# A change to a kernel

A Trainium2 kernel in raw Bass. Each change is traced through the code before it is run; then its result is given, and at the end why.

## The inputs

From the reference program:

~~~python
kernel_name = 'mk_xattn_ffn_d1_seqx_r4_24dd10'
~~~

The reference program's inputs, by name, type and shape:

~~~text
x: float32 [4, 512, 512]
ctx_512: float32 [4, 512, 128]
L0_ffn_gate_w: float32 [8, 512]
L0_ffn_w1: float32 [8, 512, 352]
L0_ffn_w2: float32 [8, 352, 512]
L0_ffn_w3: float32 [8, 512, 352]
L0_ffn_sw1: float32 [512, 352]
L0_ffn_sw2: float32 [352, 512]
L0_ffn_sw3: float32 [512, 352]
~~~

## The kernel

This version passes the check below. Parts that the changes do not touch are left out, as marked.

~~~python
from contextlib import ExitStack
import concourse.bass as bass
from concourse import mybir
F32 = mybir.dt.float32
BF16 = mybir.dt.bfloat16
F16 = mybir.dt.float16
I32 = mybir.dt.int32
U32 = mybir.dt.uint32
ALU = mybir.AluOpType
ACT = mybir.ActivationFunctionType
AX = mybir.AxisListType
P = 128
LN_EPS = 1e-5
ROUTED_SCALE = 2.5
W_SCALE = 256.0
G_SCALE = 16.0
QH = 32
TOP_K = 2
def xattn_ffn_kernel(nc, x, ctx_in, gate_w, w1, w2, w3, sw1, sw2, sw3, out):
    B, S, D = x.shape
    C = ctx_in.shape[2]
    E, _, H = w1.shape
    HD = D // QH
    KV = C // HD
    G = QH // KV
    ST = S // P
    N = B * S
    NT = N // P
    DC = D // P
    XC = D + C
    BLK = XC // P
    HC = -(-H // P)
    HL = H - (HC - 1) * P
    RT = (N * TOP_K) // P + E
    TILES = NT + RT
    SLOTS = TILES * P
    ROW = D + 4
    NPART = 3
    QP = (0, 1, 2, 0, 1, 0)
    KP = (0, 0, 0, 1, 1, 2)
    KR = HD * len(QP)
    NSLOT = 4
    UN = KV
    LOADS = 16 * (len(QP) + len(KP) + 1)
    SCALE = float(HD) ** -0.5
    assert HD == 16 and ST == 4 and G == 4 and UN % NSLOT == 0 and KR == 96 and TILES % 2 == 0
    x_rows = x.rearrange("b s d -> (b s) d")
    ctx_rows = ctx_in.rearrange("b s d -> (b s) d")
    out_rows = out.rearrange("b s d -> (b s) d")
    parts_d = nc.dram_tensor("parts_scratch", (NPART, B, XC, S), BF16).ap()
    attn_d = nc.dram_tensor("attn_scratch", ((B + 1) * S, D), F32).ap()
    x1_d = nc.dram_tensor("x1_scratch", (N, D), F32).ap()
    xs_d = nc.dram_tensor("slots_in_scratch", (SLOTS, ROW), F32).ap()
    ys_d = nc.dram_tensor("slots_out_scratch", (SLOTS, D), F32).ap()
    with ExitStack() as whole:
        def sb(stack, name, shape, dt):
            return stack.enter_context(nc.sbuf_tensor(name, shape, dt))
        def pb(stack, name, shape, dt):
            return stack.enter_context(nc.psum_tensor(name, shape, dt))
        def sem(stack, name):
            return stack.enter_context(nc.semaphore(name))
        W13 = sb(whole, "W13", [P, E + 1, DC, 2, 2 * H], F16)
        W2 = sb(whole, "W2", [P, E + 1, HC, 2, D], F16)
        identf = sb(whole, "identf", [P, P], F32)
        with ExitStack() as st:
# ... lines 66 to 74 left out
            stage = sb(st, "stage", [P, NPART, BLK, S], BF16)
# ... lines 76 to 85 left out
            with nc.Block() as block:
                @block.sync
                def _(sp):
                    def load(b, t):
                        at = bass.ds(b * S + t * P, P)
                        sp.dma_start(xin[:, t, 0:D], x_rows[at, :]).then_inc(s_xin[t], 16)
                        sp.dma_start(xin[:, t, D:XC], ctx_rows[at, :]).then_inc(s_xin[t], 16)
                    def step(b, last):
                        if not last:
                            for t in range(ST):
                                sp.wait_ge(s_rest, ST * b + t + 1)
                                sp.wait_ge(s_part[0], ST * b + t + 1)
                                load(b + 1, t)
                        for a in range(NPART):
                            sp.wait_ge(s_evac[a], ST * b + ST)
                            sp.dma_start(parts_d[a, bass.ds(b, 1)].rearrange("o (k p) s -> p (o k) s", p=P),
                                         stage[:, a]).then_inc(s_stored, 16)
                    for t in range(ST):
                        load(0, t)
                    with sp.Fori(0, B - 1) as b:
                        step(b, False)
                    step(B - 1, True)
                    sp.wait_ge(s_stored, 16 * NPART * B)
                @block.gpsimd
                def _(pool):
                    nc.gpsimd.memset(identb[:], 0.0).then_inc(s_id, 1)
                    nc.gpsimd.memset(identf[:], 0.0).then_inc(s_id, 1)
                    pool.wait_ge(s_id, 2)
                    for m in (identb, identf):
                        nc.gpsimd.affine_select(out=m[:], in_=m[:], compare_op=ALU.not_equal, fill=1.0, base=0,
                                                pattern=[[-1, P]], channel_multiplier=1).then_inc(s_id, 1)
                @block.vector
                def _(dve):
                    with dve.Fori(0, B) as b:
                        def aggregate(t):
                            nc.vector.bn_aggr(mv[:, t], bst[:, t]).then_inc(s_mv, 1)
# ... lines 122 to 137 left out
                        def norm(t):
                            nc.vector.tensor_scalar(xin[:, t, 0:D], xin[:, t, 0:D], mv[:, t, 0:1], rstd[:, t:t + 1],
                                                    ALU.subtract, ALU.mult).then_inc(s_xn, 1)
# ... lines 141 to 144 left out
                        def third_part(t):
                            dve.wait_ge(s_part[1], ST * b + t + 1)
                            nc.vector.tensor_tensor(part[:, t % 2, 2], rest[:, t % 2], part[:, t % 2, 1],
                                                    ALU.subtract).then_inc(s_part[2], 1)
                        def evac(t):
                            dve.wait_ge(s_turned[1], ST * b + t + 1)
                            nc.vector.tensor_copy(stage[:, 1, :, t * P:(t + 1) * P], psT[NPART * (t % 2) + 1][:])\
                                .then_inc(s_evac[1], 1)
                        for t in range(ST + 2):
                            if t < ST:
# ... lines 155 to 157 left out
                                third_part(t - 1)
                            if 0 <= t - 2 < ST:
                                if t == 2:
                                    dve.wait_ge(s_stored, 16 * NPART * b)
                                evac(t - 2)
                @block.scalar
                def _(act):
                    with act.Fori(0, B) as b:
                        act.wait_ge(s_veps, 2 * b + 2)
                        nc.scalar.activation(sdev[:], veps[:], ACT.Sqrt).then_inc(s_sdev, 1)
                        def part0(t):
                            act.wait_ge(s_xn, ST * b + t + 1)
                            if t >= 2:
                                act.wait_ge(s_turned[0], ST * b + t - 1)
                            else:
                                act.wait_ge(s_turned[0], ST * b)
                            nc.scalar.activation(part[:, t % 2, 0], xin[:, t], ACT.Copy).then_inc(s_part[0], 1)
                        def part1(t):
                            act.wait_ge(s_rest, ST * b + t + 1)
                            nc.scalar.activation(part[:, t % 2, 1], rest[:, t % 2], ACT.Copy).then_inc(s_part[1], 1)
                        def evac(t, a):
                            act.wait_ge(s_turned[a], ST * b + t + 1)
                            nc.scalar.activation(stage[:, a, :, t * P:(t + 1) * P], psT[NPART * (t % 2) + a][:],
                                                 ACT.Copy).then_inc(s_evac[a], 1)
                        for t in range(ST + 1):
                            if t < ST:
                                part0(t)
                                part1(t)
                            if t >= 1:
                                if t == 1:
                                    act.wait_ge(s_stored, 16 * NPART * b)
                                evac(t - 1, 0)
                                evac(t - 1, 2)
                @block.tensor
                def _(pe):
                    pe.wait_ge(s_id, 4)
                    with pe.Fori(0, B) as b:
                        for t in range(ST):
                            for a in range(NPART):
                                pe.wait_ge(s_part[a], ST * b + t + 1)
                                if t >= 2:
                                    pe.wait_ge(s_evac[a], ST * b + t - 1)
                                else:
                                    pe.wait_ge(s_evac[a], ST * b)
                                for k in range(BLK):
                                    last = nc.tensor.transpose(psT[NPART * (t % 2) + a][:, k], part[:, t % 2, a, k * P:(k + 1) * P],
                                                               identb[:])
                                last.then_inc(s_turned[a], 1)
        with ExitStack() as st:
            qs = sb(st, "qs", [P, NSLOT, G, S], BF16)
            ks = sb(st, "ks", [P, NSLOT, S], BF16)
            va = sb(st, "va", [P, NSLOT, ST, 32], F32)
            pr = sb(st, "pr", [P, 2, G, S], F32)
            ot = sb(st, "ot", [P, S], F32)
            nmax = sb(st, "nmax", [P, 2, G * ST], F32)
# ... lines 213 to 215 left out
            wst = sb(st, "wst", [P, 2, DC * H], F32)
            w_scale = sb(st, "w_scale", [P, 1], F32)
            zrow = sb(st, "zrow", [P, ROW // 4], F32)
            psS = [pb(st, f"psS{i}", [P, 2, S], F32) for i in range(2)]
            psM = pb(st, "psM", [P, 2, S], F32)
            psO = pb(st, "psO", [P, S], F32)
            psX = pb(st, "psX", [P, ST, P], F32)
            s_init = sem(st, "b_init")
# ... lines 224 to 231 left out
            with nc.Block() as block:
                @block.sync
                def _(sp):
                    def load_unit(b, k):
                        n = k % NSLOT
                        b, k = b + k // UN, k % UN
                        for j, (qa, ka) in enumerate(zip(QP, KP)):
                            rows = slice(j * HD, (j + 1) * HD)
                            src = parts_d[qa, bass.ds(b, 1), k * G * HD:(k + 1) * G * HD, :]
                            sp.dma_start(qs[rows, n], src.rearrange("o (g d) s -> d (o g) s", g=G)).then_inc(s_load[n], 16)
                            src = parts_d[ka, bass.ds(b, 1), D + k * HD:D + (k + 1) * HD, :]
                            sp.dma_start(ks[rows, n], src.rearrange("o d s -> d (o s)")).then_inc(s_load[n], 16)
                        src = ctx_rows[bass.ds(b * S, S), k * HD:(k + 1) * HD]
                        sp.dma_start(va[:, n, :, 0:HD], src.rearrange("(t p) d -> p t d", p=P)).then_inc(s_load[n], 16)
                    def send_row(b, k):
                        n = k % NSLOT
                        sp.wait_ge(s_nrow, UN * b + k + 1)
                        sp.dma_start(qs[KR:KR + 1, n].rearrange("o g s -> o (g s)"), nrow[:, k % 2]).then_inc(s_row[n], 16)
                    def store(b, k):
                        kk = (k - 1) % UN
                        row0 = (b + (1 if k else 0)) * S
                        sp.wait_ge(s_out, UN * b + k + 1)
                        dst = attn_d[bass.ds(row0, S), kk * G * HD:(kk + 1) * G * HD]
                        sp.dma_start(dst.rearrange("(t p) c -> p t c", p=P), ob[:, k % 2]).then_inc(s_store[k % 2], 16)
                    def batch(b, last):
                        for k in range(UN):
                            if not last or k + 3 < UN:
                                sp.wait_ge(s_pv, 4 * (UN * b + k) + 2)
                                load_unit(b, k + 3)
                            store(b, k)
                            if not last or k + 1 < UN:
                                send_row(b, k + 1)
                    sp.wait_ge(s_init, 6)
                    for k in range(3):
                        load_unit(0, k)
                    send_row(0, 0)
                    with sp.Fori(0, B - 1) as b:
                        batch(b, False)
                    batch(B - 1, True)
                    store(B, 0)
                    sp.wait_ge(s_store[0], 16 * (UN * B // 2 + 1))
                    sp.wait_ge(s_store[1], 16 * (UN * B // 2))
                @block.tensor
                def _(pe):
                    def max_scores(b, k, j):
                        n, (t, g) = k % NSLOT, divmod(j, G)
                        u = UN * b + k
                        if j == 0:
                            pe.wait_ge(s_load[n], LOADS * (UN // NSLOT * b + k // NSLOT + 1))
                        if k >= 1 or j >= 2:
                            pe.wait_ge(s_nmax, 16 * u + j - 1)
                        nc.tensor.matmul(psM[:, j % 2], qs[0:KR, n, g, t * P:(t + 1) * P], ks[0:KR, n],
                                         start=True, stop=True).then_inc(s_mscore, 1)
                    def turn_max(b, k):
                        u = UN * b + k
                        pe.wait_ge(s_nmax, 16 * (u + 1))
                        if k >= 1:
                            pe.wait_ge(s_out, u)
                        nc.tensor.transpose(psX[0:G * ST, 0], nmax[:, k % 2], identf[:]).then_inc(s_nmaxT, 1)
                    def turn_out(b, k):
                        u = UN * b + k
                        pe.wait_ge(s_ocopy, u + 1)
                        pe.wait_ge(s_nrow, u + 1)
                        for t in range(ST):
                            last = nc.tensor.transpose(psX[:, t], ot[:, t * P:(t + 1) * P], identf[:])
                        last.then_inc(s_oT, 1)
                    def scores(b, k, t, h):
                        n, c = k % NSLOT, 2 * ST * (UN * b + k) + 2 * t + h
                        pe.wait_ge(s_exp, c + 1)
                        for g in range(2):
                            last = nc.tensor.matmul(psS[h][:, g], ks[0:KR + 1, n, t * P:(t + 1) * P],
                                                    qs[0:KR + 1, n, 2 * h + g], start=True, stop=True)
                        last.then_inc(s_score, 1)
                    def values(n, t):
                        for g in range(G):
                            last = nc.tensor.matmul(psO[32 * g:32 * g + 32], va[:, n, t], pr[:, t % 2, g],
                                                    start=(t == 0), stop=(t == ST - 1))
                        last.then_inc(s_pv, 1)
                    def batch(b, last):
                        for k in range(UN):
                            n = k % NSLOT
                            pe.wait_ge(s_row[n], 16 * (UN // NSLOT * b + k // NSLOT + 1))
                            for t in range(ST):
                                for h in range(2):
                                    scores(b, k, t, h)
                                    if not last or k + 2 < UN:
                                        for j in range(2):
                                            max_scores(b, k + 2, 4 * t + 2 * h + j)
                                if t == 0:
                                    pe.wait_ge(s_exp, 2 * ST * (UN * b + k) + 2)
                                    values((k - 1) % NSLOT, ST - 1)
                                    continue
                                if t == 1:
                                    turn_out(b, k)
                                pe.wait_ge(s_exp, 2 * ST * (UN * b + k) + 2 * t + 2)
                                values(n, t - 1)
                                if t == 2 and (not last or k + 1 < UN):
                                    turn_max(b, k + 1)
                    pe.wait_ge(s_init, 6)
                    values(NSLOT - 1, 0)
                    for j in range(G * ST):
                        max_scores(0, 0, j)
                    turn_max(0, 0)
                    for j in range(G * ST):
                        max_scores(0, 1, j)
                    with pe.Fori(0, B - 1) as b:
                        batch(b, False)
                    batch(B - 1, True)
                    pe.wait_ge(s_exp, 2 * ST * UN * B + 2)
                    values((UN - 1) % NSLOT, ST - 1)
                    pe.wait_ge(s_ocopy, UN * B + 1)
                    pe.wait_ge(s_out, UN * B)
                    for t in range(ST):
                        tail = nc.tensor.transpose(psX[:, t], ot[:, t * P:(t + 1) * P], identf[:])
                    tail.then_inc(s_oT, 1)
                @block.vector
                def _(dve):
                    def maximum(b, k, j):
                        u = UN * b + k
                        t, g = divmod(j, G)
                        if j == 0 and k >= 2:
                            dve.wait_ge(s_nmaxT, u - 1)
                        dve.wait_ge(s_mscore, 16 * u + j + 1)
                        nc.vector.tensor_reduce(nmax[:, k % 2, g * ST + t:g * ST + t + 1], psM[:, j % 2], AX.X, ALU.max,
                                                negate=True).then_inc(s_nmax, 1)
                    def row(b, k):
                        u = UN * b + k
                        dve.wait_ge(s_nmaxT, u + 1)
                        if k >= 2:
                            m = k - 2
                            dve.wait_ge(s_row[m % NSLOT], 16 * (UN // NSLOT * b + m // NSLOT + 1))
                        nc.vector.tensor_copy(nrow[:, k % 2], psX[0:G * ST, 0]).then_inc(s_nrow, 1)
                    def normalise(b, k):
                        u = UN * b + k
                        dve.wait_ge(s_oT, u + 1)
                        o = psX[:].rearrange("p t (g c) -> p t g c", g=G)
                        nc.vector.reciprocal(rec[:], o[:, :, :, HD]).then_inc(s_rec, 1)
                        dve.wait_ge(s_rec, u + 1)
                        dve.wait_ge(s_store[k % 2], 16 * (UN // 2 * b + k // 2))
                        nc.vector.tensor_tensor(ob[:, k % 2].rearrange("p t (g d) -> p t g d", g=G), o[:, :, :, 0:HD],
                                                rec[:].unsqueeze(3).to_broadcast([P, ST, G, HD]),
                                                ALU.mult).then_inc(s_out, 1)
                    def batch(b, last):
                        for k in range(UN):
                            ahead = not last or k + 2 < UN
                            for j in range(8):
                                if ahead:
                                    maximum(b, k + 2, j)
                            normalise(b, k)
                            for j in range(8, 12):
                                if ahead:
                                    maximum(b, k + 2, j)
                            if not last or k + 1 < UN:
                                row(b, k + 1)
                            for j in range(12, 16):
                                if ahead:
                                    maximum(b, k + 2, j)
                    nc.vector.memset(ks[KR:KR + 1], 1.0).then_inc(s_init, 1)
                    nc.vector.memset(va[:], 0.0).then_inc(s_init, 1)
                    nc.vector.memset(pr[:], 1.0).then_inc(s_init, 1)
                    dve.wait_ge(s_init, 3)
                    nc.vector.memset(va[:, :, :, HD:HD + 1], 1.0).then_inc(s_init, 3)
                    for j in range(G * ST):
                        maximum(0, 0, j)
                    row(0, 0)
                    for j in range(G * ST):
                        maximum(0, 1, j)
                    with dve.Fori(0, B - 1) as b:
                        batch(b, False)
                    batch(B - 1, True)
                    normalise(B, 0)
                @block.scalar
                def _(act):
                    def exps(b, k, t, h):
                        u = UN * b + k
                        act.wait_ge(s_score, 2 * ST * u + 2 * t + h + 1)
                        act.wait_ge(s_pv, ST * u + t + 1)
                        nc.scalar.activation(pr[:, t % 2, 2 * h:2 * h + 2], psS[h][:], ACT.Exp, scale=SCALE)\
                            .then_inc(s_exp, 1)
                    def copy_out(b, k):
                        u = UN * b + k
                        act.wait_ge(s_pv, ST * u + 2)
                        act.wait_ge(s_oT, u)
                        nc.scalar.activation(ot[:], psO[:], ACT.Copy).then_inc(s_ocopy, 1)
                    def batch(b):
                        for k in range(UN):
                            for t in range(ST):
                                for h in range(2):
                                    exps(b, k, t, h)
                                if t == 0:
                                    copy_out(b, k)
                    nc.scalar.activation(rec[:], identf[:, 0:ST * G].rearrange("p (t g) -> p t g", g=G), ACT.Copy).then_inc(s_exp, 2)
                    with act.Fori(0, B) as b:
                        batch(b)
                    copy_out(B, 0)
                @block.gpsimd
                def _(pool):
# ... lines 429 to 432 left out
                    for c in range(4):
                        pool.dma_start(xs_d[NT * P:SLOTS, c * ROW // 4:(c + 1) * ROW // 4].rearrange("(t p) c -> p t c", p=P),
                                       zrow[:].unsqueeze(1).to_broadcast([P, RT, ROW // 4])).then_inc(s_zd, 16)
                    def split(i, src, hi, lo):
                        c = w_scale[0:src.shape[0]]
                        if len(src.shape) == 3:
                            c = c.unsqueeze(2)
                        c = c.to_broadcast(list(src.shape))
                        nc.gpsimd.tensor_tensor(hi, src, c, ALU.mult).then_inc(s_whi, 1)
                        nc.gpsimd.tensor_tensor(src, src, c, ALU.mult).then_inc(s_wsc, 1)
                        pool.wait_ge(s_whi, i + 1)
                        pool.wait_ge(s_wsc, i + 1)
                        nc.gpsimd.tensor_tensor(lo, src, hi, ALU.subtract).then_inc(s_wlo, 1)
                    def expert(e, w1e, w3e, w2e, slot):
                        full = (HC - 1) * P
                        for half, w in enumerate((w1e, w3e)):
                            pool.wait_ge(s_zero, 3)
                            pool.wait_ge(s_wlo, 4 * e)
                            src = wst[:, half].rearrange("p (c h) -> p c h", h=H)
                            pool.dma_start(src, w.rearrange("(c p) h -> p c h", p=P)).then_inc(s_w[half], 16)
                        for half in range(2):
                            pool.wait_ge(s_w[half], 32 * e + 16)
# ... lines 455 to 466 left out
                        split(4 * e + 3, wst[0:HL, 1:2, 0:D], fold(W2[0:HL, slot, HC - 1:HC, 0]),
                              fold(W2[0:HL, slot, HC - 1:HC, 1]))
                    def fold(ap):
                        return ap.squeeze(1) if len(ap.shape) == 4 else ap
                    expert(0, sw1, sw3, sw2, E)
# ... lines 472 to 476 left out
        with ExitStack() as st_cd:
            slot_i = sb(st_cd, "slot_i", [P, TOP_K, NT], I32)
            tile_e = sb(st_cd, "tile_e", [P, TILES], I32)
            with ExitStack() as st:
# ... lines 481 to 496 left out
                before = sb(st, "before", [P, P], F32)
# ... lines 498 to 524 left out
                with nc.Block() as block:
                    @block.sync
                    def _(sp):
                        sp.dma_start(gw[:], gate_w).then_inc(s_gw, 16)
                        sp.dma_start(xr[:, :, 0:D], x_rows.rearrange("(t p) d -> p t d", p=P)).then_inc(s_lx, 16)
                        for t in range(NT):
                            if t >= 2:
                                sp.wait_ge(s_x1, t - 1)
                            sp.dma_start(ld[:, t % 2], attn_d[S + t * P:S + (t + 1) * P]).then_inc(s_la[t % 2], 16)
                        sp.wait_ge(s_x1, NT)
                        sp.dma_start(x1_d.rearrange("(t p) d -> p t d", p=P), xr[:, :, 0:D]).then_inc(s_x1d, 16)
                        sp.wait_ge(s_xn, NT)
                        sp.wait_ge(s_shw, 1)
                        sp.dma_start(xs_d[0:N].rearrange("(t p) d -> p t d", p=P), xr[:]).then_inc(s_shd, 16)
                        sp.wait_ge(s_shd, 16)
                    @block.gpsimd
                    def _(pool):
                        nc.gpsimd.iota(iota_e[:], [[0, NT], [1, E]], base=0, channel_multiplier=0,
                                       allow_small_or_imprecise_dtypes=True).then_inc(s_cst, 1)
                        nc.gpsimd.iota(iota_t[:], [[P, RT]], base=0, channel_multiplier=0,
                                       allow_small_or_imprecise_dtypes=True).then_inc(s_cst, 1)
                        nc.gpsimd.memset(ones[:], 1.0).then_inc(s_cst, 1)
                        pool.wait_ge(s_cst, 3)
                        nc.gpsimd.affine_select(out=before[:], in_=ones[:], compare_op=ALU.is_gt, fill=0.0, base=0,
                                                pattern=[[1, P]], channel_multiplier=-1).then_inc(s_cst, 1)
                        for k in range(TOP_K):
                            pool.wait_ge(s_ready if k == 0 else s_w2nd, 1)
                            for t in range(NT):
                                nc.gpsimd.indirect_dma_start(
                                    out=xs_d, out_offset=bass.IndirectOffsetOnAxis(ap=slot_i[:, k, t:t + 1], axis=0),
                                    in_=xr[:, t], in_offset=None).then_inc(s_sent, 16)
                            pool.wait_ge(s_sent, 16 * NT * (k + 1))
                    @block.scalar
                    def _(act):
                        act.wait_ge(s_veps, 1)
                        nc.scalar.activation(sdev[:], veps[:], ACT.Sqrt).then_inc(s_sdev, 1)
                        for t in range(NT):
                            act.wait_ge(s_xTp, t + 1)
                            if t >= 2:
                                act.wait_ge(s_log, t - 1)
                            nc.scalar.activation(xT[:, t % 2], psT[t % 2][:], ACT.Copy).then_inc(s_xT, 1)
                        act.wait_ge(s_log, NT)
                        nc.scalar.activation(sc[:], psL[:], ACT.Sigmoid).then_inc(s_sc, 1)
# ... lines 568 to 693 left out
                    def _(sp):
                        def load(i, j):
                            sp.dma_start(xt[:, j], xs_d[bass.ds(i * P, P), :]).then_inc(s_xt[j], 16)
                        def store(i, j):
                            sp.wait_ge(s_yo, i + 1)
                            sp.dma_start(ys_d[bass.ds(i * P, P), :], yo[:, j]).then_inc(s_yst[j], 16)
                        load(0, 0)
                        load(1, 1)
                        with sp.Fori(0, TILES // 2 - 1) as m:
                            for j in range(2):
                                sp.wait_ge(s_xT, 2 * m + j + 1)
                                sp.wait_ge(s_wt, 2 * m + j + 1)
                                load(2 * m + j + 2, j)
                                store(2 * m + j, j)
                        for j in range(2):
                            store(TILES - 2 + j, j)
                        for j in range(2):
                            sp.wait_ge(s_yst[j], 16 * (TILES // 2))
# ... lines 712 to 791 left out
                        def silu(i, j):
                            act.wait_ge(s_hu, i + 1)
                            nc.scalar.activation(sg[:, j], psH[:, 0:H], ACT.Silu, scale=1.0 / W_SCALE).then_inc(s_sg, 1)
# ... lines 795 to 856 left out
            with ExitStack() as st:
                NB = 3
# ... lines 859 to 867 left out
                    def _(sp):
                        def load(t):
                            n = t % NB
                            if t >= NB:
                                sp.wait_ge(s_o[n], 16 * (t // NB))
                            sp.dma_start(xb[:, n], x1_d[t * P:(t + 1) * P]).then_inc(s_in[n], 16)
                            sp.dma_start(yb[:, n], ys_d[t * P:(t + 1) * P]).then_inc(s_in[n], 16)
                        for t in range(NT):
                            load(t)
                            if t >= 2:
                                sp.wait_ge(s_c, t - 1)
                                sp.dma_start(out_rows[(t - 2) * P:(t - 1) * P], xb[:, (t - 2) % NB]).then_inc(s_o[(t - 2) % NB], 16)
                        for t in range(NT - 2, NT):
                            sp.wait_ge(s_c, t + 1)
                            sp.dma_start(out_rows[t * P:(t + 1) * P], xb[:, t % NB]).then_inc(s_o[t % NB], 16)
                        for n in range(NB):
                            sp.wait_ge(s_o[n], 16 * len(range(n, NT, NB)))
                    @block.gpsimd
                    def _(pool):
                        for t in range(NT):
                            n = t % NB
                            if t >= NB:
                                pool.wait_ge(s_c, t - NB + 1)
                            for k in range(TOP_K):
                                nc.gpsimd.indirect_dma_start(
                                    out=rb[:, n, k], out_offset=None, in_=ys_d,
                                    in_offset=bass.IndirectOffsetOnAxis(ap=slot_i[:, k, t:t + 1], axis=0)).then_inc(s_g[n], 16)
                    @block.vector
                    def _(dve):
                        for t in range(NT):
                            n = t % NB
                            dve.wait_ge(s_in[n], 32 * (t // NB + 1))
                            nc.vector.tensor_tensor(xb[:, n], xb[:, n], yb[:, n], ALU.add).then_inc(s_a, 1)
                            dve.wait_ge(s_g[n], 32 * (t // NB + 1))
                            nc.vector.tensor_tensor(rb[:, n, 0], rb[:, n, 0], rb[:, n, 1], ALU.add).then_inc(s_b, 1)
                            dve.wait_ge(s_a, t + 1)
                            dve.wait_ge(s_b, t + 1)
                            nc.vector.tensor_tensor(xb[:, n], xb[:, n], rb[:, n, 0], ALU.add).then_inc(s_c, 1)
_INS = ["x", "ctx_512", "L0_ffn_gate_w", "L0_ffn_w1", "L0_ffn_w2", "L0_ffn_w3", "L0_ffn_sw1", "L0_ffn_sw2", "L0_ffn_sw3"]
def kernel(**inputs):
# ... lines 908 to 913 left out
    for name in _INS:
        a = _np.ascontiguousarray(inputs[name])
        arrays[f"in_{name}_dram"] = a
        args.append(nc.dram_tensor(f"in_{name}_dram", a.shape, _mybir.dt.from_np(a.dtype), kind="ExternalInput").ap())
    shape = inputs["x"].shape
    o = nc.dram_tensor("out_0_dram", tuple(shape), _mybir.dt.float32, kind="ExternalOutput").ap()
# ... lines 920 to 923 left out
~~~

## The check

Each version is built for the chip and then run in the instruction-level simulator with its race detector on. The run must end, and the outputs must be finite and agree with the reference within bounds. A version can fail by a data race, a semaphore race, a deadlock, NaN or inf, wrong values, a read of memory that it has not written, or a refusal by the build. The simulator fills memory that was never written with NaN and refuses most reads of bytes that still belong to an earlier tile. The race detector takes semaphore waits and drains, with what follows from them, as order. Queue order serves between TensorE's matmuls and transposes, except in the row-tile case below; on another engine it does not order a compute instruction's write after an earlier compute instruction's read, whatever the distance. It also counts as data races, when nothing orders them, two engines on one PSUM bank and 32-partition quadrant, reads included; two matmuls from different row tiles of one tiling mode into one bank and quadrant; and two Pool instructions in which different Q7 cores both read or both write the same 16 partitions, the cores being counted from each operand's start partition. A wait on an engine's compute instruction covers its earlier compute instructions. Most reads of SBUF or PSUM bytes last written under another tensor's name are refused, padding included.

## Change 1, to the kernel above

~~~diff
--- before.py
+++ after.py
@@ -36,18 +36,20 @@
     SLOTS = TILES * P
     ROW = D + 4
     NPART = 3
-    QP = (0, 1, 2, 0, 1, 0)
-    KP = (0, 0, 0, 1, 1, 2)
-    KR = HD * len(QP)
+    PAIRS = ((0, 0), (1, 0), (2, 0), (0, 1), (1, 1), (0, 2))
+    NP = len(PAIRS)
+    KR = HD * NP
     NSLOT = 4
     UN = KV
-    LOADS = 16 * (len(QP) + len(KP) + 1)
+    STORES = 16 * 2 * NP
+    LOADS = 16 * 3
     SCALE = float(HD) ** -0.5
     assert HD == 16 and ST == 4 and G == 4 and UN % NSLOT == 0 and KR == 96 and TILES % 2 == 0
     x_rows = x.rearrange("b s d -> (b s) d")
     ctx_rows = ctx_in.rearrange("b s d -> (b s) d")
     out_rows = out.rearrange("b s d -> (b s) d")
-    parts_d = nc.dram_tensor("parts_scratch", (NPART, B, XC, S), BF16).ap()
+    q_d = nc.dram_tensor("q_scratch", (B, D * NP, S), BF16).ap()
+    k_d = nc.dram_tensor("k_scratch", (B, C * NP, S), BF16).ap()
     attn_d = nc.dram_tensor("attn_scratch", ((B + 1) * S, D), F32).ap()
     x1_d = nc.dram_tensor("x1_scratch", (N, D), F32).ap()
     xs_d = nc.dram_tensor("slots_in_scratch", (SLOTS, ROW), F32).ap()
@@ -90,6 +92,7 @@
                         at = bass.ds(b * S + t * P, P)
                         sp.dma_start(xin[:, t, 0:D], x_rows[at, :]).then_inc(s_xin[t], 16)
                         sp.dma_start(xin[:, t, D:XC], ctx_rows[at, :]).then_inc(s_xin[t], 16)
+                    sp.sem_inc(s_stored, 1)
                     def step(b, last):
                         if not last:
                             for t in range(ST):
@@ -97,15 +100,20 @@
                                 sp.wait_ge(s_part[0], ST * b + t + 1)
                                 load(b + 1, t)
                         for a in range(NPART):
-                            sp.wait_ge(s_evac[a], ST * b + ST)
-                            sp.dma_start(parts_d[a, bass.ds(b, 1)].rearrange("o (k p) s -> p (o k) s", p=P),
-                                         stage[:, a]).then_inc(s_stored, 16)
+                            sp.wait_ge(s_evac[a], ST * b + ST + 2)
+                            for j, (qa, ka) in enumerate(PAIRS):
+                                if qa == a:
+                                    dst = q_d[bass.ds(b, 1)].rearrange("o (k p j) s -> p (o k) j s", p=P, j=NP)[:, :, j]
+                                    sp.dma_start(dst, stage[:, a, 0:DC]).then_inc(s_stored, 16)
+                                if ka == a:
+                                    dst = k_d[bass.ds(b, 1)].rearrange("o (p j) s -> p o j s", j=NP)[:, :, j]
+                                    sp.dma_start(dst, stage[:, a, DC:BLK]).then_inc(s_stored, 16)
                     for t in range(ST):
                         load(0, t)
                     with sp.Fori(0, B - 1) as b:
                         step(b, False)
                     step(B - 1, True)
-                    sp.wait_ge(s_stored, 16 * NPART * B)
+                    sp.wait_ge(s_stored, STORES * B + 1)
                 @block.gpsimd
                 def _(pool):
                     nc.gpsimd.memset(identb[:], 0.0).then_inc(s_id, 1)
@@ -147,7 +155,7 @@
                             nc.vector.tensor_tensor(part[:, t % 2, 2], rest[:, t % 2], part[:, t % 2, 1],
                                                     ALU.subtract).then_inc(s_part[2], 1)
                         def evac(t):
-                            dve.wait_ge(s_turned[1], ST * b + t + 1)
+                            dve.wait_ge(s_turned[1], ST * b + t + 3)
                             nc.vector.tensor_copy(stage[:, 1, :, t * P:(t + 1) * P], psT[NPART * (t % 2) + 1][:])\
                                 .then_inc(s_evac[1], 1)
                         for t in range(ST + 2):
@@ -158,7 +166,7 @@
                                 third_part(t - 1)
                             if 0 <= t - 2 < ST:
                                 if t == 2:
-                                    dve.wait_ge(s_stored, 16 * NPART * b)
+                                    dve.wait_ge(s_stored, STORES * b + 1)
                                 evac(t - 2)
                 @block.scalar
                 def _(act):
@@ -167,16 +175,13 @@
                         nc.scalar.activation(sdev[:], veps[:], ACT.Sqrt).then_inc(s_sdev, 1)
                         def part0(t):
                             act.wait_ge(s_xn, ST * b + t + 1)
-                            if t >= 2:
-                                act.wait_ge(s_turned[0], ST * b + t - 1)
-                            else:
-                                act.wait_ge(s_turned[0], ST * b)
+                            act.wait_ge(s_turned[0], ST * b + t + 1)
                             nc.scalar.activation(part[:, t % 2, 0], xin[:, t], ACT.Copy).then_inc(s_part[0], 1)
                         def part1(t):
                             act.wait_ge(s_rest, ST * b + t + 1)
                             nc.scalar.activation(part[:, t % 2, 1], rest[:, t % 2], ACT.Copy).then_inc(s_part[1], 1)
                         def evac(t, a):
-                            act.wait_ge(s_turned[a], ST * b + t + 1)
+                            act.wait_ge(s_turned[a], ST * b + t + 3)
                             nc.scalar.activation(stage[:, a, :, t * P:(t + 1) * P], psT[NPART * (t % 2) + a][:],
                                                  ACT.Copy).then_inc(s_evac[a], 1)
                         for t in range(ST + 1):
@@ -185,20 +190,20 @@
                                 part1(t)
                             if t >= 1:
                                 if t == 1:
-                                    act.wait_ge(s_stored, 16 * NPART * b)
+                                    act.wait_ge(s_stored, STORES * b + 1)
                                 evac(t - 1, 0)
                                 evac(t - 1, 2)
                 @block.tensor
                 def _(pe):
+                    for a in range(NPART):
+                        pe.sem_inc(s_turned[a], 2)
+                        pe.sem_inc(s_evac[a], 2)
                     pe.wait_ge(s_id, 4)
                     with pe.Fori(0, B) as b:
                         for t in range(ST):
                             for a in range(NPART):
                                 pe.wait_ge(s_part[a], ST * b + t + 1)
-                                if t >= 2:
-                                    pe.wait_ge(s_evac[a], ST * b + t - 1)
-                                else:
-                                    pe.wait_ge(s_evac[a], ST * b)
+                                pe.wait_ge(s_evac[a], ST * b + t + 1)
                                 for k in range(BLK):
                                     last = nc.tensor.transpose(psT[NPART * (t % 2) + a][:, k], part[:, t % 2, a, k * P:(k + 1) * P],
                                                                identb[:])
@@ -216,8 +221,8 @@
             wst = sb(st, "wst", [P, 2, DC * H], F32)
             w_scale = sb(st, "w_scale", [P, 1], F32)
             zrow = sb(st, "zrow", [P, ROW // 4], F32)
-            psS = [pb(st, f"psS{i}", [P, 2, S], F32) for i in range(2)]
-            psM = pb(st, "psM", [P, 2, S], F32)
+            psS = [pb(st, f"psS{i}", [P, S], F32) for i in range(2)]
+            psM = pb(st, "psM", [P, 2, 2, S], F32)
             psO = pb(st, "psO", [P, S], F32)
             psX = pb(st, "psX", [P, ST, P], F32)
             s_init = sem(st, "b_init")
@@ -235,12 +240,10 @@
                     def load_unit(b, k):
                         n = k % NSLOT
                         b, k = b + k // UN, k % UN
-                        for j, (qa, ka) in enumerate(zip(QP, KP)):
-                            rows = slice(j * HD, (j + 1) * HD)
-                            src = parts_d[qa, bass.ds(b, 1), k * G * HD:(k + 1) * G * HD, :]
-                            sp.dma_start(qs[rows, n], src.rearrange("o (g d) s -> d (o g) s", g=G)).then_inc(s_load[n], 16)
-                            src = parts_d[ka, bass.ds(b, 1), D + k * HD:D + (k + 1) * HD, :]
-                            sp.dma_start(ks[rows, n], src.rearrange("o d s -> d (o s)")).then_inc(s_load[n], 16)
+                        src = q_d[bass.ds(b, 1), k * G * KR:(k + 1) * G * KR, :]
+                        sp.dma_start(qs[0:KR, n], src.rearrange("o (g r) s -> r (o g) s", g=G)).then_inc(s_load[n], 16)
+                        src = k_d[bass.ds(b, 1), k * KR:(k + 1) * KR, :]
+                        sp.dma_start(ks[0:KR, n], src.rearrange("o r s -> r (o s)")).then_inc(s_load[n], 16)
                         src = ctx_rows[bass.ds(b * S, S), k * HD:(k + 1) * HD]
                         sp.dma_start(va[:, n, :, 0:HD], src.rearrange("(t p) d -> p t d", p=P)).then_inc(s_load[n], 16)
                     def send_row(b, k):
@@ -250,17 +253,19 @@
                     def store(b, k):
                         kk = (k - 1) % UN
                         row0 = (b + (1 if k else 0)) * S
-                        sp.wait_ge(s_out, UN * b + k + 1)
+                        sp.wait_ge(s_out, UN * b + k + 2)
                         dst = attn_d[bass.ds(row0, S), kk * G * HD:(kk + 1) * G * HD]
                         sp.dma_start(dst.rearrange("(t p) c -> p t c", p=P), ob[:, k % 2]).then_inc(s_store[k % 2], 16)
                     def batch(b, last):
                         for k in range(UN):
+                            if not last or k + 1 < UN:
+                                send_row(b, k + 1)
                             if not last or k + 3 < UN:
                                 sp.wait_ge(s_pv, 4 * (UN * b + k) + 2)
                                 load_unit(b, k + 3)
                             store(b, k)
-                            if not last or k + 1 < UN:
-                                send_row(b, k + 1)
+                    for n in range(2):
+                        sp.sem_inc(s_store[n], 1)
                     sp.wait_ge(s_init, 6)
                     for k in range(3):
                         load_unit(0, k)
@@ -269,8 +274,8 @@
                         batch(b, False)
                     batch(B - 1, True)
                     store(B, 0)
-                    sp.wait_ge(s_store[0], 16 * (UN * B // 2 + 1))
-                    sp.wait_ge(s_store[1], 16 * (UN * B // 2))
+                    sp.wait_ge(s_store[0], 16 * (UN * B // 2 + 1) + 1)
+                    sp.wait_ge(s_store[1], 16 * (UN * B // 2) + 1)
                 @block.tensor
                 def _(pe):
                     def max_scores(b, k, j):
@@ -278,30 +283,33 @@
                         u = UN * b + k
                         if j == 0:
                             pe.wait_ge(s_load[n], LOADS * (UN // NSLOT * b + k // NSLOT + 1))
-                        if k >= 1 or j >= 2:
-                            pe.wait_ge(s_nmax, 16 * u + j - 1)
-                        nc.tensor.matmul(psM[:, j % 2], qs[0:KR, n, g, t * P:(t + 1) * P], ks[0:KR, n],
-                                         start=True, stop=True).then_inc(s_mscore, 1)
+                        if j % 2 == 0 and (k >= 1 or j >= 4):
+                            pe.wait_ge(s_nmax, 8 * u + j // 2 - 1)
+                        mm = nc.tensor.matmul(psM[:, j // 2 % 2, j % 2], qs[0:KR, n, g, t * P:(t + 1) * P], ks[0:KR, n],
+                                              start=True, stop=True)
+                        if j % 2:
+                            mm.then_inc(s_mscore, 1)
                     def turn_max(b, k):
                         u = UN * b + k
-                        pe.wait_ge(s_nmax, 16 * (u + 1))
+                        pe.wait_ge(s_nmax, 8 * (u + 1))
                         if k >= 1:
                             pe.wait_ge(s_out, u)
                         nc.tensor.transpose(psX[0:G * ST, 0], nmax[:, k % 2], identf[:]).then_inc(s_nmaxT, 1)
-                    def turn_out(b, k):
+                    def turn_out(b, k, row):
                         u = UN * b + k
                         pe.wait_ge(s_ocopy, u + 1)
-                        pe.wait_ge(s_nrow, u + 1)
+                        if row:
+                            pe.wait_ge(s_nrow, u + 2)
+                        else:
+                            pe.wait_ge(s_out, u + 1)
                         for t in range(ST):
                             last = nc.tensor.transpose(psX[:, t], ot[:, t * P:(t + 1) * P], identf[:])
                         last.then_inc(s_oT, 1)
-                    def scores(b, k, t, h):
-                        n, c = k % NSLOT, 2 * ST * (UN * b + k) + 2 * t + h
-                        pe.wait_ge(s_exp, c + 1)
-                        for g in range(2):
-                            last = nc.tensor.matmul(psS[h][:, g], ks[0:KR + 1, n, t * P:(t + 1) * P],
-                                                    qs[0:KR + 1, n, 2 * h + g], start=True, stop=True)
-                        last.then_inc(s_score, 1)
+                    def scores(b, k, t, g):
+                        n = k % NSLOT
+                        pe.wait_ge(s_exp, ST * G * (UN * b + k) + G * t + g + 1)
+                        nc.tensor.matmul(psS[g % 2][:], ks[0:KR + 1, n, t * P:(t + 1) * P], qs[0:KR + 1, n, g],
+                                         start=True, stop=True).then_inc(s_score, 1)
                     def values(n, t):
                         for g in range(G):
                             last = nc.tensor.matmul(psO[32 * g:32 * g + 32], va[:, n, t], pr[:, t % 2, g],
@@ -311,23 +319,28 @@
                         for k in range(UN):
                             n = k % NSLOT
                             pe.wait_ge(s_row[n], 16 * (UN // NSLOT * b + k // NSLOT + 1))
+                            more = not last or k + 1 < UN
                             for t in range(ST):
-                                for h in range(2):
-                                    scores(b, k, t, h)
-                                    if not last or k + 2 < UN:
-                                        for j in range(2):
-                                            max_scores(b, k + 2, 4 * t + 2 * h + j)
+                                scores(b, k, t, 0)
+                                scores(b, k, t, 1)
+                                pe.wait_ge(s_exp, ST * G * (UN * b + k) + G * t + 2)
                                 if t == 0:
-                                    pe.wait_ge(s_exp, 2 * ST * (UN * b + k) + 2)
                                     values((k - 1) % NSLOT, ST - 1)
-                                    continue
-                                if t == 1:
-                                    turn_out(b, k)
-                                pe.wait_ge(s_exp, 2 * ST * (UN * b + k) + 2 * t + 2)
-                                values(n, t - 1)
-                                if t == 2 and (not last or k + 1 < UN):
+                                else:
+                                    if t == 1:
+                                        pe.wait_ge(s_ocopy, UN * b + k + 1)
+                                    values(n, t - 1)
+                                scores(b, k, t, 2)
+                                scores(b, k, t, 3)
+                                if not last or k + 2 < UN:
+                                    for g in range(G):
+                                        max_scores(b, k + 2, G * t + g)
+                                if t == 0 and more:
                                     turn_max(b, k + 1)
+                                if t == 2:
+                                    turn_out(b, k, more)
                     pe.wait_ge(s_init, 6)
+                    pe.sem_inc(s_oT, 1)
                     values(NSLOT - 1, 0)
                     for j in range(G * ST):
                         max_scores(0, 0, j)
@@ -337,23 +350,19 @@
                     with pe.Fori(0, B - 1) as b:
                         batch(b, False)
                     batch(B - 1, True)
-                    pe.wait_ge(s_exp, 2 * ST * UN * B + 2)
+                    pe.wait_ge(s_exp, ST * G * UN * B + 2)
                     values((UN - 1) % NSLOT, ST - 1)
-                    pe.wait_ge(s_ocopy, UN * B + 1)
-                    pe.wait_ge(s_out, UN * B)
-                    for t in range(ST):
-                        tail = nc.tensor.transpose(psX[:, t], ot[:, t * P:(t + 1) * P], identf[:])
-                    tail.then_inc(s_oT, 1)
+                    turn_out(B, 0, False)
                 @block.vector
                 def _(dve):
-                    def maximum(b, k, j):
+                    def maximum(b, k, i):
                         u = UN * b + k
-                        t, g = divmod(j, G)
-                        if j == 0 and k >= 2:
+                        t, g = i // 2, i % 2 * 2
+                        if i == 0 and k >= 2:
                             dve.wait_ge(s_nmaxT, u - 1)
-                        dve.wait_ge(s_mscore, 16 * u + j + 1)
-                        nc.vector.tensor_reduce(nmax[:, k % 2, g * ST + t:g * ST + t + 1], psM[:, j % 2], AX.X, ALU.max,
-                                                negate=True).then_inc(s_nmax, 1)
+                        dve.wait_ge(s_mscore, 8 * u + i + 1)
+                        to = nmax[:, k % 2].rearrange("p (g t) -> p g t", t=ST)[:, g:g + 2, t]
+                        nc.vector.tensor_reduce(to, psM[:, i % 2], AX.X, ALU.max, negate=True).then_inc(s_nmax, 1)
                     def row(b, k):
                         u = UN * b + k
                         dve.wait_ge(s_nmaxT, u + 1)
@@ -363,61 +372,57 @@
                         nc.vector.tensor_copy(nrow[:, k % 2], psX[0:G * ST, 0]).then_inc(s_nrow, 1)
                     def normalise(b, k):
                         u = UN * b + k
-                        dve.wait_ge(s_oT, u + 1)
+                        dve.wait_ge(s_oT, u + 2)
                         o = psX[:].rearrange("p t (g c) -> p t g c", g=G)
                         nc.vector.reciprocal(rec[:], o[:, :, :, HD]).then_inc(s_rec, 1)
                         dve.wait_ge(s_rec, u + 1)
-                        dve.wait_ge(s_store[k % 2], 16 * (UN // 2 * b + k // 2))
+                        dve.wait_ge(s_store[k % 2], 16 * (UN // 2 * b + k // 2) + 1)
                         nc.vector.tensor_tensor(ob[:, k % 2].rearrange("p t (g d) -> p t g d", g=G), o[:, :, :, 0:HD],
                                                 rec[:].unsqueeze(3).to_broadcast([P, ST, G, HD]),
                                                 ALU.mult).then_inc(s_out, 1)
                     def batch(b, last):
                         for k in range(UN):
                             ahead = not last or k + 2 < UN
-                            for j in range(8):
+                            for i in range(8):
                                 if ahead:
-                                    maximum(b, k + 2, j)
-                            normalise(b, k)
-                            for j in range(8, 12):
-                                if ahead:
-                                    maximum(b, k + 2, j)
-                            if not last or k + 1 < UN:
-                                row(b, k + 1)
-                            for j in range(12, 16):
-                                if ahead:
-                                    maximum(b, k + 2, j)
+                                    maximum(b, k + 2, i)
+                                if i == 1 and (not last or k + 1 < UN):
+                                    row(b, k + 1)
+                                if i == 5:
+                                    normalise(b, k)
+                    dve.sem_inc(s_out, 1)
                     nc.vector.memset(ks[KR:KR + 1], 1.0).then_inc(s_init, 1)
                     nc.vector.memset(va[:], 0.0).then_inc(s_init, 1)
                     nc.vector.memset(pr[:], 1.0).then_inc(s_init, 1)
                     dve.wait_ge(s_init, 3)
                     nc.vector.memset(va[:, :, :, HD:HD + 1], 1.0).then_inc(s_init, 3)
-                    for j in range(G * ST):
-                        maximum(0, 0, j)
+                    for i in range(8):
+                        maximum(0, 0, i)
                     row(0, 0)
-                    for j in range(G * ST):
-                        maximum(0, 1, j)
+                    for i in range(8):
+                        maximum(0, 1, i)
                     with dve.Fori(0, B - 1) as b:
                         batch(b, False)
                     batch(B - 1, True)
                     normalise(B, 0)
                 @block.scalar
                 def _(act):
-                    def exps(b, k, t, h):
+                    def exps(b, k, t, g):
                         u = UN * b + k
-                        act.wait_ge(s_score, 2 * ST * u + 2 * t + h + 1)
-                        act.wait_ge(s_pv, ST * u + t + 1)
-                        nc.scalar.activation(pr[:, t % 2, 2 * h:2 * h + 2], psS[h][:], ACT.Exp, scale=SCALE)\
-                            .then_inc(s_exp, 1)
+                        act.wait_ge(s_score, ST * G * u + G * t + g + 1)
+                        if g == 0:
+                            act.wait_ge(s_pv, ST * u + t + 1)
+                        nc.scalar.activation(pr[:, t % 2, g], psS[g % 2][:], ACT.Exp, scale=SCALE).then_inc(s_exp, 1)
                     def copy_out(b, k):
                         u = UN * b + k
                         act.wait_ge(s_pv, ST * u + 2)
-                        act.wait_ge(s_oT, u)
+                        act.wait_ge(s_oT, u + 1)
                         nc.scalar.activation(ot[:], psO[:], ACT.Copy).then_inc(s_ocopy, 1)
                     def batch(b):
                         for k in range(UN):
                             for t in range(ST):
-                                for h in range(2):
-                                    exps(b, k, t, h)
+                                for g in range(G):
+                                    exps(b, k, t, g)
                                 if t == 0:
                                     copy_out(b, k)
                     nc.scalar.activation(rec[:], identf[:, 0:ST * G].rearrange("p (t g) -> p t g", g=G), ACT.Copy).then_inc(s_exp, 2)
~~~

### Trace

1. Hunks in order.
- Constants: `PAIRS` replaces `QP`/`KP`; `KR = HD * NP` = 96; `STORES` = 16·2·6 = 192; `LOADS` = 48; DRAM `q_d`, `k_d` replace `parts_d`.
- Block 1 SP: `sem_inc(s_stored, 1)`, twelve stores per batch, waits shifted.
- Block 1 DVE, ACT, PE: `s_turned`/`s_evac` start at 2; the split waits become one.
- PSUM: `psS` 2×[P,S], `psM` [P,2,2,S].
- Block 2 SP: two wide loads plus `va`; `send_row` moves first; `s_store` starts at 1.
- Block 2 PE: paired max scores, one score per g, `turn_max` at t=0, `turn_out` at t=2; `s_oT` starts at 1.
- Block 2 DVE: 8 maxima per unit, `row` after i=1, `normalise` after i=5; `s_out` starts at 1.
- Block 2 ACT: one exp per g.

2. Shapes. HD=16 gives D=512; G=4 gives KV=8, so C=128, XC=640, BLK=5, DC=4. The q store hits row (k·128+p)·6+j with shape [128,4,S] against `stage[:, a, 0:DC]`. The k store gives [128,1,S] against `stage[:, a, DC:BLK]`. Unit k reads q rows 384k+96g+(6d+j) and k rows 96k+(6d+j). Both operands order the contraction as 6d+j, so the product pairs qa with ka as before. All 3072 and 768 rows are written: each j occurs once as q and once as k. The stores interleave but share no byte. The block-1 wait `STORES * B + 1` precedes the loads.

3. Block 1 counts, T=ST·b+t. `part0` waits `s_turned[0]` ≥ T+1, which with offset 2 means transpose T-2 is done, PE's last read of `part[:, t % 2, 0]`. T=0 and T=1 pass on the initial 2. T=4 needs 5, hence transpose 2. Are `part1` and `third_part` still safe across batches? ACT ran `evac(T-2, 2)` before `part1(T)`, and its wait on `s_turned[2]` covers the a=1 transposes. `third_part` waits on `s_part[1]`, which carries the same order. PE T waits `s_evac[a]` ≥ T+1, so evacuation T-2 is over.

4. Are the two incrementers of `s_evac[a]` ordered? ACT or DVE evacuates after `s_turned[a]` ≥ 3, from a transpose behind PE's `sem_inc(s_evac[a], 2)`. For `s_stored`, SP adds 1 first. ACT and DVE wait 1 at b=0 and 193 at b=1. Could batch-0 stores race DVE's wait for 1? The a=0 store needs ACT's evacuation T=3; PE reaches T=3 only after T=2, a=1 saw `s_evac[1]` ≥ 3, DVE's evacuation 0, which lies after that DVE wait. In batch 1, the a=0 stores follow ACT's wait for 193. Both orders hold. SP's wait `ST * b + ST + 2` means four evacuations of the batch.
The lines of `first_rest` are left out; no printed wait depends on them in a changed way.

5. The Trainium skill's DMA rules say a DMA semaphore must be 0 at first use and be waited for in multiples of 16. `s_stored` and `s_store[n]` now begin at 1. Does that break a wait? Each threshold is 16m+1, so the full count is still demanded, and no intermediate value reaches it early. Whether a builder check objects is not stated; a residual risk remains here.

6. PSUM: `psS` 2 banks, `psM` 4, `psO` 1, `psX` 1, total 8. Each max or score matmul writes exactly one bank. `tensor_reduce` takes [P,2,S] from two banks to [P,2], legal fp32 SBUF output. Pair i holds j=2i, 2i+1, so t=i//2 and g=2(i%2), +1; the output columns g·4+t and (g+1)·4+t match the old layout.

7. `psM` reuse: at even j, `s_nmax` ≥ 8u+i-1 means maximum i-2 is over. Unit 0 skips i=0,1 only. `s_mscore` rises on odd j, matching 8u+i+1, and covers the even matmul ahead of it.

8. Scores, e=16u+4t+g: wait e+1 with initial 2 from ACT, so exp e-2 is done and `psS[g % 2]` is free. `values(n, t - 1)` follows `s_exp` ≥ 16u+4t+2, all four exps of t-1. `values(u,t)` lifts `s_pv` to 4u+3+t; exp (t, g=0) asks 4u+t+1, exactly `values(t-2)`. The other three exps follow that wait on ACT.

9. `psO`: `turn_out` left t=1; does its `s_ocopy` wait go too? No: `if t == 1: pe.wait_ge(s_ocopy, UN * b + k + 1)` stays before the restarting values. `copy_out(u)` needs `s_pv` 4u+2, issued at t=0, and `s_oT` ≥ u+1, `turn_out(u-1)`. No cycle: its four preceding exps need only t=0 scores.

10. `psX`: `turn_max(u+1)` waits `s_nmax` ≥ 8(u+2) and `s_out` ≥ u+1. With offset 1 the latter is `normalise(u-1)`. At u=0 it passes on the initial 1; does `row(0,0)` still protect the bank? The 16th maximum comes after `row(0,0)` on DVE, so `s_nmax` covers it. `turn_out(u)` waits `s_nrow` ≥ u+2, `row(u+1)` finished. On the last unit `s_out` ≥ u+1 replaces that. `normalise(u)` waits `s_oT` ≥ u+2. The final `turn_out(B, 0, False)` uses u=8B with the same arithmetic.

11. `rec` is rewritten by `reciprocal(u)` after being read by the multiply of u-1, both on DVE. The order comes through `s_oT`, whose `turn_out` waited on `s_nrow` from `row(u+1)` after `normalise(u-1)`; in the final unit through `s_out`.

12. Early `send_row(u+1)`: could it overwrite qs row 96 while unit u-3 reads it? It waits `s_nrow` u+2, behind `s_nmaxT` u+2, from PE in unit u, after the scores of u-3. For `nrow`, `row(b,1)` has no own wait, but `turn_max` follows PE's `s_row` wait for unit u-1. `load_unit(u+3)` still waits `s_pv` 4u+2, the end of values on slot u-1.

13. Cycle hunt, unit u. PE: max j0–3, `turn_max(u+1)`, j4–11, `turn_out(u)`, j12–15. DVE: i0, i1, `row(u+1)`, i2–5, `normalise(u)`, i6, i7. i4's matmuls need i2, after `row`, whose `turn_max` was already issued. `turn_out` needs only `row`. j14 needs i5, before `normalise`. SP sends `row(u+1)` first, which DVE makes before `normalise(u)`, and the data of u+2 was requested in unit u-1. No cycle appears.

14. Stores: `s_out` ≥ u+2 is `normalise(u)`; `s_store` threshold 16(4b+k//2)+1 means store u-2 landed. The end waits 16(4B+1)+1 and 16·4B+1 match the number of stores.

15. No fault was found. The riskiest access is the earlier `turn_max` write into `psX`, closed by `pe.wait_ge(s_out, u)` together with `pe.wait_ge(s_nmax, 8 * (u + 1))`. The remaining doubt is the mixed use of DMA semaphores in step 5. A pass is forecast.

Verdict before the run: it passes the check (chance of passing: 85 in 100).

### Result

The version passed the check.

## Why change 1 passed

A near version was refused by the build:

~~~text
AssertionError: Cannot rearrange SBTensorHandle or PSumTensorHandle across different partitions
  line 924, in kernel: xattn_ffn_kernel(nc, *args, o)
  line 230, in xattn_ffn_kernel: @block.sync
  line 270, in _: load_unit(0, k)
  line 241, in load_unit: sp.dma_start(qs[rows, n].rearrange("(a d) g s -> a d g s", a=reps),
~~~

From that version to this one (the hunks that bear on the fault; 3 others are left out):

~~~diff
--- before.py
+++ after.py
@@ -37,9 +37,11 @@
     ROW = D + 4
     NPART = 3
-    RUNS = (3, 2, 1)
-    KR = HD * sum(RUNS)
+    PAIRS = ((0, 0), (1, 0), (2, 0), (0, 1), (1, 1), (0, 2))
+    NP = len(PAIRS)
+    KR = HD * NP
     NSLOT = 4
     UN = KV
-    LOADS = 16 * (2 * len(RUNS) + 1)
+    STORES = 16 * 2 * NP
+    LOADS = 16 * 3
     SCALE = float(HD) ** -0.5
     assert HD == 16 and ST == 4 and G == 4 and UN % NSLOT == 0 and KR == 96 and TILES % 2 == 0
@@ -47,5 +49,6 @@
     ctx_rows = ctx_in.rearrange("b s d -> (b s) d")
     out_rows = out.rearrange("b s d -> (b s) d")
-    parts_d = nc.dram_tensor("parts_scratch", (NPART, B, XC, S), BF16).ap()
+    q_d = nc.dram_tensor("q_scratch", (B, D * NP, S), BF16).ap()
+    k_d = nc.dram_tensor("k_scratch", (B, C * NP, S), BF16).ap()
     attn_d = nc.dram_tensor("attn_scratch", ((B + 1) * S, D), F32).ap()
     x1_d = nc.dram_tensor("x1_scratch", (N, D), F32).ap()
@@ -99,6 +102,11 @@
                         for a in range(NPART):
                             sp.wait_ge(s_evac[a], ST * b + ST + 2)
-                            sp.dma_start(parts_d[a, bass.ds(b, 1)].rearrange("o (k p) s -> p (o k) s", p=P),
-                                         stage[:, a]).then_inc(s_stored, 16)
+                            for j, (qa, ka) in enumerate(PAIRS):
+                                if qa == a:
+                                    dst = q_d[bass.ds(b, 1)].rearrange("o (k p j) s -> p (o k) j s", p=P, j=NP)[:, :, j]
+                                    sp.dma_start(dst, stage[:, a, 0:DC]).then_inc(s_stored, 16)
+                                if ka == a:
+                                    dst = k_d[bass.ds(b, 1)].rearrange("o (p j) s -> p o j s", j=NP)[:, :, j]
+                                    sp.dma_start(dst, stage[:, a, DC:BLK]).then_inc(s_stored, 16)
                     for t in range(ST):
                         load(0, t)
@@ -233,15 +241,8 @@
                         n = k % NSLOT
                         b, k = b + k // UN, k % UN
-                        at = bass.ds(b, 1)
-                        row0 = 0
-                        for m, reps in enumerate(RUNS):
-                            rows = slice(row0, row0 + reps * HD)
-                            row0 += reps * HD
-                            src = parts_d[0:reps, at, k * G * HD:(k + 1) * G * HD, :]
-                            sp.dma_start(qs[rows, n].rearrange("(a d) g s -> a d g s", a=reps),
-                                         src.rearrange("a o (g d) s -> a d (o g) s", g=G)).then_inc(s_load[n], 16)
-                            src = parts_d[m, at, D + k * HD:D + (k + 1) * HD, :]
-                            sp.dma_start(ks[rows, n].rearrange("(a d) s -> a d s", a=reps),
-                                         src.to_broadcast([reps, HD, S])).then_inc(s_load[n], 16)
+                        src = q_d[bass.ds(b, 1), k * G * KR:(k + 1) * G * KR, :]
+                        sp.dma_start(qs[0:KR, n], src.rearrange("o (g r) s -> r (o g) s", g=G)).then_inc(s_load[n], 16)
+                        src = k_d[bass.ds(b, 1), k * KR:(k + 1) * KR, :]
+                        sp.dma_start(ks[0:KR, n], src.rearrange("o r s -> r (o s)")).then_inc(s_load[n], 16)
                         src = ctx_rows[bass.ds(b * S, S), k * HD:(k + 1) * HD]
                         sp.dma_start(va[:, n, :, 0:HD], src.rearrange("(t p) d -> p t d", p=P)).then_inc(s_load[n], 16)
~~~

The easiest place to break was the new layout of `qs` and `ks`, where row 6d+j interleaves pair j with feature d.

The near version had three stacked runs. It split the partition dimension of an SBUF tensor, `qs[rows, n].rearrange("(a d) g s -> a d g s", a=reps)`, and the build answered "Cannot rearrange SBTensorHandle or PSumTensorHandle across different partitions". That rule comes from the message. The Trainium skill's DMA page describes a matching hazard on the chip: the partition is taken from dim 0 only, and later steps stay inside that partition's row.

The passing version keeps the SBUF side a plain slice, `qs[0:KR, n]` and `ks[0:KR, n]`. All regrouping is done on the DRAM side, `src.rearrange("o (g r) s -> r (o g) s", g=G)`. This works because the stores already interleave the pairs, in `q_d` through `"o (k p j) s -> p (o k) j s"` and in `k_d` through `"o (p j) s -> p o j s"`. Unit k then finds its 96 rows per g at 384k+96g, and its 96 key rows at 96k. Both operands use one order of the contraction, so the pairing survives.

The new view in `maximum`, `"p (g t) -> p g t"`, leaves p whole. The moved waits also count out. For example, `turn_max(u+1)` needs `s_out` at u+1, which with the initial 1 is `normalise(u-1)`.

The trace in hindsight. The forecast was right. Steps 2, 6, 8 and 10 carry it: layout, eight PSUM banks, `s_exp`/`s_pv` counts and `psX` reuse all recount. Step 2 used plain SBUF slices but never tested the rule on splitting partitions, so the near version's risk was closed only in passing.

Step 9 is false in "need only t=0 scores": the exps also wait for `s_pv` at 4u+1, which is `values(u-1,2)`, issued in the previous unit. Step 13 is false in "`turn_out` needs only `row`": it also waits for `s_ocopy` at u+1, already awaited at t=1. Neither changes the verdict.

The doubt in step 5 is settled for the build and simulator. On the chip, DMA semaphores that start at 1 against the skill's "must be 0 at first DMA use" are not run.

To carry over. When many small DMAs into SBUF are merged into wide ones, check that each SBUF-side view leaves the partition dimension unsplit and that the regrouping sits on the DRAM side, then recount that both matmul operands use the same contraction order.
